# A change to a kernel

A Trainium2 kernel in Tile for eight cores. Each change is traced through the code before it is run; then its result is given, and at the end why.

## The inputs

From the reference program:

~~~python
kernel_name = 'mk_decoder_preln_d1_seqx_r8_758483'
~~~

The reference program's inputs, by name, type and shape, before any split over the cores:

~~~text
x: bfloat16 [16, 56, 128]
ctx_768: bfloat16 [16, 1500, 96]
L0_attn_W_qkv: bfloat16 [128, 384]
L0_attn_b_qkv: bfloat16 [384]
L0_attn_W_out: bfloat16 [128, 128]
L0_attn_b_out: bfloat16 [128]
L0_xattn_Wq: bfloat16 [128, 1024]
L0_xattn_Wkv: bfloat16 [96, 2048]
L0_xattn_Wproj: bfloat16 [1024, 128]
L0_xattn_bproj: bfloat16 [128]
L0_ffn_gate_w: bfloat16 [8, 128]
L0_ffn_ln_gamma: bfloat16 [128]
L0_ffn_ln_beta: bfloat16 [128]
L0_ffn_fc1s: bfloat16 [8, 512, 128]
L0_ffn_b1s: bfloat16 [8, 512]
L0_ffn_fc2s: bfloat16 [8, 128, 512]
L0_ffn_b2s: bfloat16 [8, 128]
~~~

## The kernel

This version passes the check below.

~~~python
import numpy as np
import ml_dtypes
import concourse.bass as bass
from concourse import mybir
F32 = mybir.dt.float32
BF = mybir.dt.bfloat16
FH = mybir.dt.float16
ALU = mybir.AluOpType
ACTF = mybir.ActivationFunctionType
AX = mybir.AxisListType
ENG = mybir.EngineType
EPS = 1e-5
ALL = [list(range(8))]
TIE = 2.0 ** -37
def input_shard_spec():
    m = ("core_a", "core_b", "hbm")
    return {
        "x": (m, None, None),
        "ctx_768": (m, None, None),
        "L0_xattn_Wq": (None, m),
        "L0_xattn_Wproj": (m, None),
        "L0_ffn_fc1s": (m, None, None),
        "L0_ffn_fc2s": (m, None, None),
        "L0_ffn_b1s": (m, None),
    }
def _consts():
    p = np.arange(128)
    c = np.zeros((128, 24), np.float32)
    for j in range(4):
        c[:, j] = ((p // 8) % 4 == j)
    c[:, 4] = p < 127
    c[:, 5] = p == 127
    c[:, 6] = p % 64 < 56
    for e in range(8):
        c[:, 8 + e] = ((p < 24) & (p % 8 == e)) | (p == 56) | (p == 57)
        c[:, 16 + e] = -1.0 * ((p >= 32) & (p < 56) & ((p - 32) % 8 == e))
    t = np.arange(896)
    idx = np.stack([-(t // 128) * 128 * TIE, -(t % 128) * TIE]).astype(ml_dtypes.bfloat16)
    own = np.zeros((8, 2, 128), np.float32)
    for r in range(8):
        i = 112 * r + np.where(p < 64, np.minimum(p, 55), 56 + np.minimum(p - 64, 55))
        own[r, 0], own[r, 1] = (i // 128) * 128 * TIE, (i % 128) * TIE
    own = np.repeat(own[:, :, None, :], 8, axis=2).astype(ml_dtypes.bfloat16)
    eo = np.zeros((128, 2, 56), np.float16)
    for b in range(2):
        for s in range(56):
            eo[64 * b + s, s % 2, 28 * b + s // 2] = 1
    return c, idx, own, eo
def kernel(tc, ins, outs):
    nc = tc.nc
    V, S, G, T, SY = nc.vector, nc.scalar, nc.gpsimd, nc.tensor, nc.sync
    out = outs[0]
    ins = {k: v[tuple(slice(None) for _ in v.shape)] for k, v in ins.items()}
    cnp, inp, onp, enp = _consts()
    ctab = nc.inline_tensor(cnp, name="ctab")
    itab = nc.inline_tensor(inp, name="itab")
    otab = nc.inline_tensor(onp, name="otab")
    etab = nc.inline_tensor(enp.reshape(128, 112), name="etab")
    with tc.sbuf_pool(name="sb", bufs=1) as sb, tc.psum_pool(name="ps", bufs=1) as ps, \
            tc.manual_schedule(engines={ENG.PE, ENG.DVE, ENG.Activation, ENG.SP, ENG.Pool}):
        def t(shape, dt, name, tag=None, bufs=None):
            return sb.tile(shape, dt, name=name, tag=tag or name, bufs=bufs or 1)
        def psS(name, shape=(128, 2, 512), dt=F32):
            return ps.tile(list(shape), dt, name=name, tag="S", bufs=2)
        def psO(i, name, shape=(128, 512), dt=F32):
            return ps.tile(list(shape), dt, name=name, tag=f"O{i}", bufs=1)
        def psM(shape, dt, name):
            return ps.tile(shape, dt, name=name, tag="M", bufs=2)
        def gather(dst, src):
            with tc.collective(replica_groups=ALL, shared_outs=[dst], sems=1) as cc:
                (rv,) = cc.sems
                cc.remote_dma_broadcast_einops(dst, src, remote_sem=rv, repeat="R p f -> S p R f")
                cc.wait_inc(rv, 16, acquire=[dst])
        xs = t([128, 128], BF, "xs")
        xflat = ins["x"].rearrange("b s d -> (b s) d")
        V.memset(xs[96:128, :], 0.0)
        SY.dma_start(xs[0:64, :], xflat[0:64])
        S.dma_start(xs[64:120, :], xflat[56:112])
        cst = t([128, 24], F32, "cst")
        SY.dma_start(cst[:], ctab[:, :])
        wqkv = t([128, 384], BF, "wqkv")
        S.dma_start(wqkv[:], ins["L0_attn_W_qkv"][:, :])
        wq2 = t([128, 128], BF, "wq2")
        SY.dma_start(wq2[:], ins["L0_xattn_Wq"][:, :])
        wp2 = t([128, 128], BF, "wp2")
        SY.dma_start(wp2[:], ins["L0_xattn_Wproj"][:, :])
        S.preload_act_table(ACTF.Exp)
        ident = t([128, 128], BF, "ident")
        V.memset(ident[:], 1.0)
        rows = t([3, 128], BF, "rows")
        rowp = t([1, 256], BF, "rowp")
        G.affine_select(out=ident[:], in_=ident[:], pattern=[[-1, 128]], compare_op=ALU.is_equal, fill=0.0, base=0, channel_multiplier=1)
        G.dma_start(rows[:], ins["L0_attn_b_qkv"].rearrange("(a b) -> a b", a=3))
        y1 = [t([125, 12, 97], BF, f"y{b}") for b in range(2)]
        G.memset(y1[0][:, :, 96:97], 1.0)
        P1 = t([128, 904], BF, "P1")
        G.memset(P1[:, 896:904], 1.0)
        pid = G.partition_id()
        identh = t([128, 128], FH, "identh")
        mhalf = t([128, 1], F32, "mhalf")
        V.memset(mhalf[:], -0.5)
        ones1 = t([1, 128], BF, "ones1")
        V.memset(ones1[:], 1.0)
        v9 = t([128, 16, 9], FH, "v9")
        V.memset(v9[:], 0.0)
        V.memset(v9[0:56, :, 8:9], 1.0)
        V.memset(v9[64:120, :, 8:9], 1.0)
        oT = t([96, 16, 2, 64], FH, "oT")
        V.memset(oT[:, :, :, 56:64], 0.0)
        V.tensor_copy(identh[:], ident[:])
        wout = t([128, 128], BF, "wout")
        ysrc = [ins["ctx_768"][b].rearrange("(p t) c -> p t c", t=12) for b in range(2)]
        SY.dma_start(y1[0][0:112, :, 0:96], ysrc[0][0:112])
        SY.dma_start(y1[0][112:125, :, 0:96], ysrc[0][112:125])
        SY.dma_start(wout[:], ins["L0_attn_W_out"][:, :])
        f1 = t([128, 4, 128], BF, "f1")
        SY.dma_start(f1[:], ins["L0_ffn_fc1s"][0].rearrange("(c p) d -> p c d", p=128))
        f2 = t([128, 512], BF, "f2")
        SY.dma_start(f2[:], ins["L0_ffn_fc2s"][0])
        rows2 = t([2, 128], BF, "rows2")
        SY.dma_start(rows2[0:1, :], ins["L0_ffn_ln_gamma"].unsqueeze(0))
        SY.dma_start(rows2[1:2, :], ins["L0_ffn_ln_beta"].unsqueeze(0))
        g8 = t([8, 128], BF, "g8")
        SY.dma_start(g8[:], ins["L0_ffn_gate_w"][:, :])
        b1r = t([1, 512], BF, "b1r")
        SY.dma_start(b1r[:], ins["L0_ffn_b1s"])
        wk2 = t([96, 128], BF, "wk2")
        wv2 = t([96, 128], BF, "wv2")
        def norm(src, tag):
            st = t([128, 6], F32, tag + "st")
            mv = t([128, 2], F32, tag + "mv")
            ve = t([128, 1], F32, tag + "ve")
            rs = t([128, 1], F32, tag + "rs")
            V.bn_stats(st[:], src)
            V.bn_aggr(mv[:], st[:])
            V.tensor_scalar(ve[:], mv[:, 1:2], EPS, None, op0=ALU.add)
            G.tensor_tensor(rs[:], ve[:], mhalf[:], ALU.pow)
            xn = t([128, 128], FH, tag + "xn")
            V.tensor_scalar(xn[:], src, mv[:, 0:1], rs[:], op0=ALU.subtract, op1=ALU.mult)
            return xn
        xn = norm(xs[:], "l1")
        G.dma_start(wk2[:], ins["L0_xattn_Wkv"][:, bass.ds(pid * 128, 128)])
        G.dma_start(wv2[:], ins["L0_xattn_Wkv"][:, bass.ds(pid * 128 + 1024, 128)])
        G.dma_start(rowp[:, 0:128], ins["L0_attn_b_out"].unsqueeze(0))
        G.dma_start(rowp[:, 128:256], ins["L0_xattn_bproj"].unsqueeze(0))
        pr = psS("pr", (128, 3), BF)
        T.transpose(pr[:], rows[:], ident[0:3, 0:3])
        cols = t([128, 5], F32, "cols")
        S.copy(cols[:, 0:3], pr[:])
        cq = t([128, 1], F32, "cq")
        S.activation(cq[:], cols[:, 0:1], ACTF.Copy, scale=cst[:, 3:4])
        pt = psM([128, 128], FH, "pt1")
        T.transpose(pt[:], xn[:], identh[:])
        xnT = t([128, 128], FH, "xnT")
        V.tensor_copy(xnT[:], pt[:])
        pq_ = psM([128, 128], F32, "pq_")
        T.matmul(pq_[:], lhsT=wqkv[:, 0:128], rhs=xnT[:], start=True, stop=True)
        pk_ = psO(0, "pk_", (128, 128))
        T.matmul(pk_[:], lhsT=wqkv[:, 128:256], rhs=xnT[:], start=True, stop=True)
        pq2 = psO(1, "pq2", (128, 128))
        T.matmul(pq2[:], lhsT=wqkv[:, 0:128], rhs=xnT[:], start=True, stop=True)
        pv = psM([128, 128], F32, "pv")
        T.matmul(pv[:], lhsT=xnT[:], rhs=wqkv[:, 256:384], start=True, stop=True)
        qm = t([128, 3, 128], FH, "qm")
        qm3 = t([128, 128], FH, "qm3")
        kT = t([128, 128], FH, "kT")
        V.scalar_tensor_tensor(out=qm[:], in0=pq_[:].unsqueeze(1).to_broadcast([128, 3, 128]), scalar=cols[:, 0:1],
                               in1=cst[:, 0:3].unsqueeze(2).to_broadcast([128, 3, 128]), op0=ALU.add, op1=ALU.mult)
        S.activation(kT[:], pk_[:], ACTF.Identity, bias=cols[:, 1:2])
        S.activation(qm3[:], pq2[:], ACTF.Identity, scale=cst[:, 3:4], bias=cq[:])
        V.tensor_scalar(v9[:, :, 0:8], pv[:].rearrange("p (h d) -> p h d", d=8), cst[:, 6:7], None, op0=ALU.mult)
        for half in range(2):
            s1 = psS(f"s1{half}")
            for g2 in range(2):
                g = half * 2 + g2
                gr = slice(32 * g, 32 * g + 32)
                for b in range(2):
                    T.matmul(s1[64 * b:64 * b + 64, g2, 0:168].rearrange("p (j q) -> p j q", j=3),
                             lhsT=kT[gr, 64 * b:64 * b + 64], rhs=qm[gr, :, 64 * b:64 * b + 56], start=True, stop=True)
                    T.matmul(s1[64 * b:64 * b + 64, g2, 168:224],
                             lhsT=kT[gr, 64 * b:64 * b + 64], rhs=qm3[gr, 64 * b:64 * b + 56], start=True, stop=True)
            S.activation(P1[:, half * 448:half * 448 + 448].rearrange("p (g c) -> p g c", g=2), s1[:, :, 0:224], ACTF.Exp)
        pw = psM([128, 3, 128], BF, "pw")
        T.transpose(pw[:, 0, :], wq2[:], ident[:])
        T.transpose(pw[:, 1, 0:96], wk2[:], ident[0:96, 0:96])
        T.transpose(pw[:, 2, 0:96], wv2[:], ident[0:96, 0:96])
        wT = t([128, 3, 128], BF, "wT")
        V.tensor_copy(wT[:, 0, :], pw[:, 0, :])
        V.tensor_copy(wT[:, 1:3, 0:96], pw[:, 1:3, 0:96])
        pam = [psO(i, f"pam{i}") for i in range(2)]
        aw = t([128, 2, 96], FH, "aw")
        mw = t([96, 2, 128], FH, "mw")
        for i in range(2):
            r = slice(64 * i, 64 * i + 64)
            T.matmul(pam[i][:, 0:96], lhsT=wT[r, 0, :], rhs=wT[r, 1, 0:96], start=True, stop=True)
        for i in range(2):
            r = slice(64 * i, 64 * i + 64)
            T.matmul(pam[i][0:96, 128:256], lhsT=wT[r, 2, 0:96], rhs=wp2[r, :], start=True, stop=True)
        V.tensor_copy(aw[:, 0, :], pam[0][:, 0:96])
        V.tensor_copy(aw[:, 1, :], pam[1][:, 0:96])
        S.copy(mw[:, 0, :], pam[0][0:96, 128:256])
        S.copy(mw[:, 1, :], pam[1][0:96, 128:256])
        awa = t([128, 8, 192], FH, "awa")
        mwa = t([96, 8, 256], FH, "mwa")
        gather(awa[:], aw[:].rearrange("p a c -> p (a c)"))
        gather(mwa[:], mw[:].rearrange("p a c -> p (a c)"))
        G.memset(y1[1][:, :, 95:97], 1.0)
        SY.dma_start(y1[1][0:112, :, 0:96], ysrc[1][0:112])
        SY.dma_start(y1[1][112:125, :, 0:96], ysrc[1][112:125])
        o1 = psM([128, 16, 9], F32, "o1")
        for h in range(16):
            for b in range(2):
                T.matmul(o1[64 * b:64 * b + 64, h, :], lhsT=P1[64 * b:64 * b + 64, h * 56:h * 56 + 64],
                         rhs=v9[64 * b:64 * b + 64, h, :], start=True, stop=True)
        yT = [t([96, 12, 128], BF, f"yT{b}") for b in range(2)]
        def ytrans(b, eng):
            py = psS(f"py{b}", (96, 2, 8, 128), BF)
            for k in range(12):
                T.transpose(py[:, k // 6, k % 6, 0:125], y1[b][:, k, 0:96], ident[0:125, 0:125])
            (eng.copy if eng is S else eng.tensor_copy)(yT[b][:, :, 0:125].rearrange("p (a k) c -> p a k c", a=2), py[:, :, 0:6, 0:125])
        ytrans(0, S)
        rc1 = t([128, 16], F32, "rc1")
        V.reciprocal(rc1[:], o1[:, :, 8])
        on1 = t([128, 16, 8], FH, "on1")
        V.tensor_tensor(on1[:], o1[:, :, 0:8], rc1[:].unsqueeze(2).to_broadcast([128, 16, 8]), ALU.mult)
        pa = psM([128, 128], FH, "pa")
        T.transpose(pa[:], on1[:].rearrange("p h d -> p (h d)"), identh[:])
        aT = t([128, 128], FH, "aT")
        V.tensor_scalar(aT[:], pa[:], cols[:, 2:3], float(1.0 / np.sqrt(128.0)), op0=ALU.add, op1=ALU.mult)
        po = psM([128, 128], F32, "po")
        T.matmul(po[:], lhsT=ones1[:], rhs=rowp[:, 0:128], start=True, stop=False)
        T.matmul(po[:], lhsT=aT[:], rhs=wout[:], start=False, stop=True)
        x1 = t([128, 128], F32, "x1")
        V.tensor_tensor(x1[:], po[:], xs[:], ALU.add)
        C1 = t([128, 128], FH, "C1")
        G.affine_select(out=C1[:], in_=ident[:], pattern=[[0, 128]], compare_op=ALU.not_equal, fill=-1.0, base=-127, channel_multiplier=1)
        identf = t([128, 128], F32, "identf")
        G.tensor_copy(identf[:], ident[:])
        e127 = t([1, 128], BF, "e127")
        G.memset(e127[:], 0.0)
        G.memset(e127[:, 127:128], 1.0)
        xn2 = norm(x1[:], "l2")
        LW = t([128, 128], FH, "LW")
        fT = t([128, 1024], FH, "fT")
        fraw = t([128, 512], BF, "fraw")
        fw = t([128, 8, 1024], FH, "fw")
        pf = psS("pf", (128, 2, 1024), BF)
        for c in range(4):
            T.transpose(pf[:, 0, 128 * c:128 * c + 128], f1[:, c, :], ident[:])
        for c in range(4):
            T.transpose(pf[:, 1, 128 * c:128 * c + 128], f2[:, 128 * c:128 * c + 128], ident[:])
        S.copy(fraw[:], pf[:, 0, 0:512])
        S.copy(fT[:, 512:1024], pf[:, 1, 0:512])
        pr2 = psO(0, "pr2", (128, 2), BF)
        T.transpose(pr2[:], rows2[:], ident[0:2, 0:2])
        S.copy(cols[:, 3:5], pr2[:])
        gm = t([8, 1], F32, "gm")
        gc = t([8, 128], F32, "gc")
        gT = t([128, 8], F32, "gT")
        pt2 = psM([128, 128], FH, "pt2")
        T.transpose(pt2[:], xn2[:], identh[:])
        xn2T = t([128, 128], FH, "xn2T")
        V.tensor_copy(xn2T[:], pt2[:])
        ytrans(1, S)
        qT = [[t([96, 448], FH, f"qT{b}{i}") for i in range(2)] for b in range(2)]
        for b in range(2):
            for i in range(2):
                pq = psM([96, 448], F32, f"pq{b}{i}") if b == 0 else psO(i, f"pq{b}{i}", (96, 448))
                for k in range(8):
                    h = 8 * i + k
                    T.matmul(pq[:, k * 56:k * 56 + 56], lhsT=awa[:, h // 2, 96 * (h % 2):96 * (h % 2) + 96],
                             rhs=xn2T[:, 64 * b:64 * b + 56], start=True, stop=True)
                if b == 0 and i == 1:
                    S.copy(qT[b][i][:], pq[:])
                else:
                    V.tensor_copy(qT[b][i][:], pq[:])
        V.tensor_scalar(LW[:], C1[:], cols[:, 3:4], None, op0=ALU.mult)
        V.tensor_copy(LW[:, 127:128], cols[:, 4:5])
        b2r = t([1, 1024], BF, "b2r")
        SY.dma_start(b2r[:], ins["L0_ffn_b2s"].rearrange("e d -> (e d)").unsqueeze(0))
        EO = t([128, 112], FH, "EO")
        SY.dma_start(EO[:], etab[:, :])
        spa = t([64, 8, 112], BF, "spa")
        G.memset(spa[0:32], 0.0)
        G.memset(spa[32:64], 1.0)
        SY.dma_start(spa[56:58].rearrange("p r f -> p (r f)"), itab[:, :])
        sel = t([64, 8, 128], BF, "sel")
        G.tensor_copy(sel[:], cst[0:64, 8:16].unsqueeze(2).to_broadcast([64, 8, 128]))
        G.dma_start(sel[58:60].rearrange("p a b -> p (a b)"), otab[bass.ds(pid, 1)].rearrange("r i e f -> (r i) (e f)"))
        EF = t([128, 112], F32, "EF")
        G.tensor_copy(EF[:], EO[:])
        hs = [t([128, 4, 2, 64], FH, f"hs{i}") for i in range(3)]
        for i in range(3):
            G.memset(hs[i][:, :, :, 56:64], 0.0)
        def side(i):
            if i == 3:
                pf3 = psM([128, 512], F32, "pf3")
                T.matmul(pf3[:], lhsT=LW[:], rhs=fraw[:], start=True, stop=False)
                T.matmul(pf3[:], lhsT=e127[:], rhs=b1r[:], start=False, stop=True)
                V.tensor_copy(fT[:, 0:512], pf3[:])
                gather(fw[:], fT[:])
                V.reduce_sum(gm[:], g8[:], axis=AX.X)
                V.tensor_scalar(gm[:], gm[:], 1.0 / 128.0, None, op0=ALU.mult)
                V.tensor_scalar(gc[:], g8[:], gm[:], None, op0=ALU.subtract)
            elif i == 6:
                pgc = psM([128, 8], F32, "pgc")
                T.transpose(pgc[:], gc[:], identf[0:8, 0:8])
                V.tensor_copy(gT[:], pgc[:])
        on = [t([128, 7, 96], FH, f"on{b}") for b in range(2)]
        rc = [[t([128, 4 - i], F32, f"rc{b}{i}") for i in range(2)] for b in range(2)]
        oo = {}
        Ps = {}
        def smm(b, k):
            s2 = psS(f"s2{b}_{k}")
            for i in range(2):
                T.matmul(s2[0:125, i, 0:448], lhsT=yT[b][:, k, 0:125], rhs=qT[b][i][:], start=True, stop=True)
            P = t([125, 896], BF, f"P{b}_{k}", tag="P", bufs=6)
            S.activation(P[:].rearrange("p (a c) -> p a c", a=2), s2[0:125, :, 0:448], ACTF.Exp, scale=0.125)
            Ps[b, k] = P
        def pvmm(b, k):
            if k == 0:
                oo[b] = [psO(i, f"oo{b}{i}") for i in range(2)]
            P = Ps.pop((b, k))
            for j in range(7):
                bank, col = (0, j) if j < 4 else (1, j - 4)
                T.matmul(oo[b][bank][:, col * 97:col * 97 + 97], lhsT=P[:, 128 * j:128 * j + 128], rhs=y1[b][:, k, :],
                         start=(k == 0 and j in (0, 4)), stop=(k == 11), skip_group_check=True)
        def normalize(b):
            for i, lo, n in ((0, 0, 4), (1, 4, 3)):
                o3 = oo[b][i][:, 0:97 * n].rearrange("p (j c) -> p j c", c=97)
                V.reciprocal(rc[b][i][:], o3[:, :, 96])
                V.tensor_tensor(on[b][:, lo:lo + n, :], o3[:, :, 0:96], rc[b][i][:].unsqueeze(2).to_broadcast([128, n, 96]), ALU.mult)
        pend = []
        for i in range(24):
            b, k = divmod(i, 12)
            smm(b, k)
            pend.append((b, k))
            lag = 2 if i < 12 else 4
            while len(pend) > lag:
                pvmm(*pend.pop(0))
                if pend[0] == (1, 0):
                    normalize(0)
            side(i)
        for bk in pend:
            pvmm(*bk)
        S.preload_act_table(ACTF.Gelu_apprx_tanh)
        pot0 = psM([96, 896], FH, "pot0")
        for j in range(7):
            T.transpose(pot0[:, 128 * j:128 * j + 128], on[0][:, j, :], identh[:])
        S.copy(oT[:, :, 0, 0:56], pot0[:].rearrange("p (h s) -> p h s", s=56))
        normalize(1)
        pota = psM([96, 512], FH, "pota")
        for j in range(4):
            T.transpose(pota[:, 128 * j:128 * j + 128], on[1][:, j, :], identh[:])
        V.tensor_copy(oT[:, 0:9, 1, 0:56], pota[:, 0:504].rearrange("p (h s) -> p h s", s=56))
        potb = psS("potb", (96, 512), FH)
        for j in range(3, 7):
            T.transpose(potb[:, 128 * j - 384:128 * j - 256], on[1][:, j, :], identh[:])
        S.copy(oT[:, 9:16, 1, 0:56], potb[:, 120:512].rearrange("p (h s) -> p h s", s=56))
        px = psM([128, 128], F32, "px")
        T.matmul(px[:], lhsT=ones1[:], rhs=rowp[:, 128:256], start=True, stop=False)
        for h in range(16):
            T.matmul(px[:], lhsT=oT[:, h].rearrange("p b s -> p (b s)"), rhs=mwa[:, h // 2, 128 * (h % 2):128 * (h % 2) + 128], start=False, stop=(h == 15))
        x2 = t([128, 128], F32, "x2")
        V.tensor_tensor(x2[:], px[:], x1[:], ALU.add)
        pxt = psM([128, 128], F32, "pxt")
        T.transpose(pxt[:], x2[:], identf[:])
        x2T = t([128, 128], F32, "x2T")
        S.copy(x2T[:], pxt[:])
        st3 = t([128, 6], F32, "st3")
        mv3 = t([128, 2], F32, "mv3")
        V.bn_stats(st3[:], x2[:])
        V.bn_aggr(mv3[:], st3[:])
        ve3 = t([128, 2], F32, "ve3")
        V.tensor_scalar(ve3[:, 0:1], mv3[:, 1:2], EPS, None, op0=ALU.add)
        V.tensor_scalar(ve3[:, 1:2], mv3[:, 1:2], 1.0 + EPS, EPS * EPS, op0=ALU.mult, op1=ALU.add)
        rs3 = t([128, 2], F32, "rs3")
        G.tensor_tensor(rs3[:], ve3[:], mhalf[:].to_broadcast([128, 2]), ALU.pow)
        pg = psM([128, 8], F32, "pg")
        T.matmul(pg[:], lhsT=x2T[:], rhs=gT[:], start=True, stop=True)
        oe = [psO(i, f"oe{i}") for i in range(2)]
        for i in range(2):
            T.matmul(oe[i][:], lhsT=ones1[:], rhs=b2r[:, 512 * i:512 * i + 512], start=True, stop=False, skip_group_check=True)
        v3 = t([128, 3, 8], F32, "v3")
        th = t([128, 8], F32, "th")
        S.activation(th[:], pg[:], ACTF.Tanh, scale=rs3[:, 0:1])
        z = t([128, 128], FH, "z")
        V.tensor_scalar(z[:], x2[:], mv3[:, 0:1], rs3[:, 1:2], op0=ALU.subtract, op1=ALU.mult)
        pz = psM([128, 128], FH, "pz")
        T.transpose(pz[:], z[:], identh[:])
        zT = t([128, 128], FH, "zT")
        S.activation(zT[:], pz[:], ACTF.Identity, scale=cst[:, 4:5], bias=cst[:, 5:6])
        V.tensor_scalar(v3[:, 0, :], th[:], 1.0, 0.5, op0=ALU.add, op1=ALU.mult)
        vb = v3[:].rearrange("p a e -> p (a e)").bitcast(BF).rearrange("p (n two) -> p n two", two=2)[:, :, 1]
        V.tensor_tensor(v3[:, 1, :], v3[:, 0, :], vb[:, 0:8], ALU.subtract)
        V.tensor_tensor(v3[:, 2, :], v3[:, 1, :], vb[:, 8:16], ALU.subtract)
        psp = psM([64, 128], BF, "psp")
        T.transpose(psp[0:24, :], vb, ident[:])
        T.transpose(psp[32:56, :], vb, ident[:])
        spT = t([64, 128], BF, "spT")
        V.tensor_copy(spT[0:24, 0:112].rearrange("p (b s) -> p b s", b=2), psp[0:24, :].rearrange("p (b s) -> p b s", b=2)[:, :, 0:56])
        gather(spa[0:24], spT[0:24, 0:112])
        V.tensor_copy(spT[32:56, :], psp[32:56, :])
        for e in range(8):
            V.tensor_scalar(sel[32:56, e, :], spT[32:56, :], cst[32:56, 16 + e:17 + e], None, op0=ALU.mult)
        u = t([128, 128], F32, "u")
        xu = t([128, 128], F32, "xu")
        V.tensor_scalar(u[:], x2[:], mv3[:, 0:1], rs3[:, 0:1], op0=ALU.subtract, op1=ALU.mult)
        V.tensor_tensor(xu[:], x2[:], u[:], ALU.add)
        Ev = t([128, 8, 112], FH, "Ev")
        for e in range(8):
            G.tensor_scalar(Ev[:, e, :], EO[:], v3[:, 0, e:e + 1], None, op0=ALU.mult)
        oes = [t([128, 4, 128], FH, f"oes{i}") for i in range(2)]
        zv = zT[:].rearrange("p (b s) -> p b s", b=2)[:, :, 0:56]
        def fc1(e):
            ph = psM([128, 448], F32, f"ph{e}")
            for c in range(4):
                T.matmul(ph[:, 112 * c:112 * c + 112].rearrange("p (b s) -> p b s", b=2),
                         lhsT=fw[:, e, 128 * c:128 * c + 128], rhs=zv, start=True, stop=True)
            S.activation(hs[e % 3][:, :, :, 0:56], ph[:].rearrange("p (c b s) -> p c b s", b=2, s=56), ACTF.Gelu_apprx_tanh)
        def fc2(e):
            for c in range(4):
                T.matmul(oe[e // 4][:, (e % 4) * 128:(e % 4) * 128 + 128], lhsT=hs[e % 3][:, c].rearrange("p b s -> p (b s)"),
                         rhs=fw[:, e, 512 + 128 * c:640 + 128 * c], start=False, stop=(c == 3), skip_group_check=True)
        rank = [t([128, 1], F32, f"rank{e}") for e in range(8)]
        dw = [t([128, 112], FH, f"dw{e}") for e in range(8)]
        acts = (4, 6)
        dds = {}
        def dmm(e):
            dds[e] = psS(f"dd{e}")
            for i in range(2):
                T.matmul(dds[e][:, i, 0:448], lhsT=sel[:, e, :], rhs=spa[:, 4 * i:4 * i + 4, :], start=True, stop=True)
        def rk(e):
            dd = dds.pop(e)
            act = e in acts
            jk = t([128, 2, 448], BF, f"jk{e}", tag="jka" if act else "jkv", bufs=1)
            if act:
                S.activation(jk[:], dd[:, :, 0:448], ACTF.Sign, accum_out=rank[e][:])
            else:
                V.tensor_scalar(jk[:], dd[:, :, 0:448], 0.0, None, op0=ALU.is_gt, op1=ALU.add, accum_out=rank[e][:])
        def weigh(e):
            V.scalar_tensor_tensor(out=dw[e][:], in0=rank[e][:].to_broadcast([128, 112]), scalar=-672.0 if e in acts else 111.5,
                                   in1=Ev[:, e, :], op0=ALU.is_lt, op1=ALU.mult)
        for e in range(5):
            fc1(e)
            if e >= 1:
                fc2(e - 1)
        dmm(0)
        rk(0)
        dmm(1)
        rk(1)
        V.tensor_copy(oes[0][:], oe[0][:].rearrange("p (e d) -> p e d", e=4))
        fc1(5)
        fc2(4)
        fc1(6)
        fc2(5)
        dmm(2)
        rk(2)
        fc1(7)
        fc2(6)
        fc2(7)
        S.copy(oes[1][:], oe[1][:].rearrange("p (e d) -> p e d", e=4))
        weigh(0)
        weigh(1)
        dmm(3)
        rk(3)
        dmm(4)
        rk(4)
        res = [psM([56, 128], F32, f"res{i}") for i in range(2)]
        for i in range(2):
            T.matmul(res[i][:], lhsT=EF[:, 56 * i:56 * i + 56], rhs=xu[:], start=True, stop=False, skip_group_check=True)
        def comb(e, stop=False):
            for i in range(2):
                T.matmul(res[i][:], lhsT=dw[e][:, 56 * i:56 * i + 56], rhs=oes[e // 4][:, e % 4, :], start=False, stop=stop, skip_group_check=True)
        comb(0)
        comb(1)
        weigh(2)
        weigh(3)
        dmm(5)
        rk(5)
        dmm(6)
        rk(6)
        comb(2)
        comb(3)
        weigh(4)
        dmm(7)
        rk(7)
        weigh(5)
        weigh(6)
        comb(4)
        comb(5)
        comb(6)
        weigh(7)
        comb(7, True)
        ro = t([56, 256], BF, "ro")
        V.tensor_copy(ro[:, 0:128], res[0][:])
        S.copy(ro[:, 128:256], res[1][:])
        every = t([56, 8, 256], BF, "every")
        gather(every[:], ro[:])
        ov = out.rearrange("(r b) s e -> r (b s e)", r=8).rearrange("r (p f) -> p r f", f=256)
        SY.dma_start(ov, every[:])
~~~

## The check

Each version is built for the chip and then run in the instruction-level simulator with its race detector on. The run must end, and the outputs must be finite and agree with the reference within bounds. A version can fail by a data race, a semaphore race, a deadlock, NaN or inf, wrong values, a read of memory that it has not written, or a refusal by the build. The simulator fills memory that was never written with NaN and refuses most reads of bytes that still belong to an earlier tile. Tile gives a tile its slot at its first write; tiles of one tag take their slots in the order in which the code first writes them, while other ready work may be reordered; a deadlock over slots is found when the kernel is built.

## Change 1, to the kernel above

~~~diff
--- before.py
+++ after.py
@@ -74,6 +74,11 @@
         xs = t([128, 128], BF, "xs")
         xflat = ins["x"].rearrange("b s d -> (b s) d")
         V.memset(xs[96:128, :], 0.0)
+        wz = t([128, 512], BF, "wz")
+        V.memset(wz[:], 0.0)
+        def warm(dst, n, cols=512):
+            for _ in range(n):
+                T.matmul(dst[:, 0:cols], lhsT=wz[:, 0:128], rhs=wz[:, 0:cols], start=True, stop=True)
         SY.dma_start(xs[0:64, :], xflat[0:64])
         S.dma_start(xs[64:120, :], xflat[56:112])
         cst = t([128, 24], F32, "cst")
@@ -126,6 +131,7 @@
         SY.dma_start(b1r[:], ins["L0_ffn_b1s"])
         wk2 = t([96, 128], BF, "wk2")
         wv2 = t([96, 128], BF, "wv2")
+        G.dma_start(wk2[:], ins["L0_xattn_Wkv"][:, bass.ds(pid * 128, 128)])
         def norm(src, tag):
             st = t([128, 6], F32, tag + "st")
             mv = t([128, 2], F32, tag + "mv")
@@ -139,20 +145,23 @@
             V.tensor_scalar(xn[:], src, mv[:, 0:1], rs[:], op0=ALU.subtract, op1=ALU.mult)
             return xn
         xn = norm(xs[:], "l1")
-        G.dma_start(wk2[:], ins["L0_xattn_Wkv"][:, bass.ds(pid * 128, 128)])
         G.dma_start(wv2[:], ins["L0_xattn_Wkv"][:, bass.ds(pid * 128 + 1024, 128)])
         G.dma_start(rowp[:, 0:128], ins["L0_attn_b_out"].unsqueeze(0))
         G.dma_start(rowp[:, 128:256], ins["L0_xattn_bproj"].unsqueeze(0))
+        w0 = psS("w0")[:, 0, :]
+        warm(w0, 5)
         pr = psS("pr", (128, 3), BF)
         T.transpose(pr[:], rows[:], ident[0:3, 0:3])
         cols = t([128, 5], F32, "cols")
         S.copy(cols[:, 0:3], pr[:])
         cq = t([128, 1], F32, "cq")
         S.activation(cq[:], cols[:, 0:1], ACTF.Copy, scale=cst[:, 3:4])
+        warm(w0, 4)
         pt = psM([128, 128], FH, "pt1")
         T.transpose(pt[:], xn[:], identh[:])
         xnT = t([128, 128], FH, "xnT")
         V.tensor_copy(xnT[:], pt[:])
+        warm(w0, 1, 256)
         pq_ = psM([128, 128], F32, "pq_")
         T.matmul(pq_[:], lhsT=wqkv[:, 0:128], rhs=xnT[:], start=True, stop=True)
         pk_ = psO(0, "pk_", (128, 128))
@@ -169,6 +178,7 @@
         S.activation(kT[:], pk_[:], ACTF.Identity, bias=cols[:, 1:2])
         S.activation(qm3[:], pq2[:], ACTF.Identity, scale=cst[:, 3:4], bias=cq[:])
         V.tensor_scalar(v9[:, :, 0:8], pv[:].rearrange("p (h d) -> p h d", d=8), cst[:, 6:7], None, op0=ALU.mult)
+        warm(w0, 3)
         for half in range(2):
             s1 = psS(f"s1{half}")
             for g2 in range(2):
@@ -180,58 +190,53 @@
                     T.matmul(s1[64 * b:64 * b + 64, g2, 168:224],
                              lhsT=kT[gr, 64 * b:64 * b + 64], rhs=qm3[gr, 64 * b:64 * b + 56], start=True, stop=True)
             S.activation(P1[:, half * 448:half * 448 + 448].rearrange("p (g c) -> p g c", g=2), s1[:, :, 0:224], ACTF.Exp)
-        pw = psM([128, 3, 128], BF, "pw")
+        w1 = psO(1, "w1")
+        warm(w1, 3)
+        o1 = psM([128, 16, 9], F32, "o1")
+        for h in range(16):
+            for b in range(2):
+                T.matmul(o1[64 * b:64 * b + 64, h, :], lhsT=P1[64 * b:64 * b + 64, h * 56:h * 56 + 64],
+                         rhs=v9[64 * b:64 * b + 64, h, :], start=True, stop=True)
+        py0 = psS("py0", (96, 2, 8, 128), BF)
+        def y0t(lo, hi):
+            for k in range(lo, hi):
+                T.transpose(py0[:, k // 6, k % 6, 0:125], y1[0][:, k, 0:96], ident[0:125, 0:125])
+        pw = psM([128, 2, 128], BF, "pw")
         T.transpose(pw[:, 0, :], wq2[:], ident[:])
         T.transpose(pw[:, 1, 0:96], wk2[:], ident[0:96, 0:96])
-        T.transpose(pw[:, 2, 0:96], wv2[:], ident[0:96, 0:96])
         wT = t([128, 3, 128], BF, "wT")
-        V.tensor_copy(wT[:, 0, :], pw[:, 0, :])
-        V.tensor_copy(wT[:, 1:3, 0:96], pw[:, 1:3, 0:96])
+        S.copy(wT[:, 0:2, :], pw[:])
+        y0t(0, 4)
+        rc1 = t([128, 16], F32, "rc1")
+        V.reciprocal(rc1[:], o1[:, :, 8])
+        on1 = t([128, 16, 8], FH, "on1")
+        V.tensor_tensor(on1[:], o1[:, :, 0:8], rc1[:].unsqueeze(2).to_broadcast([128, 16, 8]), ALU.mult)
         pam = [psO(i, f"pam{i}") for i in range(2)]
         aw = t([128, 2, 96], FH, "aw")
         mw = t([96, 2, 128], FH, "mw")
         for i in range(2):
             r = slice(64 * i, 64 * i + 64)
             T.matmul(pam[i][:, 0:96], lhsT=wT[r, 0, :], rhs=wT[r, 1, 0:96], start=True, stop=True)
-        for i in range(2):
-            r = slice(64 * i, 64 * i + 64)
-            T.matmul(pam[i][0:96, 128:256], lhsT=wT[r, 2, 0:96], rhs=wp2[r, :], start=True, stop=True)
-        V.tensor_copy(aw[:, 0, :], pam[0][:, 0:96])
-        V.tensor_copy(aw[:, 1, :], pam[1][:, 0:96])
-        S.copy(mw[:, 0, :], pam[0][0:96, 128:256])
-        S.copy(mw[:, 1, :], pam[1][0:96, 128:256])
+            S.copy(aw[:, i, :], pam[i][:, 0:96])
         awa = t([128, 8, 192], FH, "awa")
         mwa = t([96, 8, 256], FH, "mwa")
         gather(awa[:], aw[:].rearrange("p a c -> p (a c)"))
-        gather(mwa[:], mw[:].rearrange("p a c -> p (a c)"))
         G.memset(y1[1][:, :, 95:97], 1.0)
         SY.dma_start(y1[1][0:112, :, 0:96], ysrc[1][0:112])
         SY.dma_start(y1[1][112:125, :, 0:96], ysrc[1][112:125])
-        o1 = psM([128, 16, 9], F32, "o1")
-        for h in range(16):
-            for b in range(2):
-                T.matmul(o1[64 * b:64 * b + 64, h, :], lhsT=P1[64 * b:64 * b + 64, h * 56:h * 56 + 64],
-                         rhs=v9[64 * b:64 * b + 64, h, :], start=True, stop=True)
-        yT = [t([96, 12, 128], BF, f"yT{b}") for b in range(2)]
-        def ytrans(b, eng):
-            py = psS(f"py{b}", (96, 2, 8, 128), BF)
-            for k in range(12):
-                T.transpose(py[:, k // 6, k % 6, 0:125], y1[b][:, k, 0:96], ident[0:125, 0:125])
-            (eng.copy if eng is S else eng.tensor_copy)(yT[b][:, :, 0:125].rearrange("p (a k) c -> p a k c", a=2), py[:, :, 0:6, 0:125])
-        ytrans(0, S)
-        rc1 = t([128, 16], F32, "rc1")
-        V.reciprocal(rc1[:], o1[:, :, 8])
-        on1 = t([128, 16, 8], FH, "on1")
-        V.tensor_tensor(on1[:], o1[:, :, 0:8], rc1[:].unsqueeze(2).to_broadcast([128, 16, 8]), ALU.mult)
         pa = psM([128, 128], FH, "pa")
         T.transpose(pa[:], on1[:].rearrange("p h d -> p (h d)"), identh[:])
         aT = t([128, 128], FH, "aT")
         V.tensor_scalar(aT[:], pa[:], cols[:, 2:3], float(1.0 / np.sqrt(128.0)), op0=ALU.add, op1=ALU.mult)
+        y0t(4, 8)
         po = psM([128, 128], F32, "po")
         T.matmul(po[:], lhsT=ones1[:], rhs=rowp[:, 0:128], start=True, stop=False)
         T.matmul(po[:], lhsT=aT[:], rhs=wout[:], start=False, stop=True)
         x1 = t([128, 128], F32, "x1")
         V.tensor_tensor(x1[:], po[:], xs[:], ALU.add)
+        y0t(8, 12)
+        yT = [t([96, 12, 128], BF, f"yT{b}") for b in range(2)]
+        S.copy(yT[0][:, :, 0:125].rearrange("p (a k) c -> p a k c", a=2), py0[:, :, 0:6, 0:125])
         C1 = t([128, 128], FH, "C1")
         G.affine_select(out=C1[:], in_=ident[:], pattern=[[0, 128]], compare_op=ALU.not_equal, fill=-1.0, base=-127, channel_multiplier=1)
         identf = t([128, 128], F32, "identf")
@@ -244,13 +249,21 @@
         fT = t([128, 1024], FH, "fT")
         fraw = t([128, 512], BF, "fraw")
         fw = t([128, 8, 1024], FH, "fw")
+        pwv = psM([128, 128], BF, "pwv")
+        T.transpose(pwv[:, 0:96], wv2[:], ident[0:96, 0:96])
+        V.tensor_copy(wT[:, 2, 0:96], pwv[:, 0:96])
         pf = psS("pf", (128, 2, 1024), BF)
         for c in range(4):
             T.transpose(pf[:, 0, 128 * c:128 * c + 128], f1[:, c, :], ident[:])
         for c in range(4):
             T.transpose(pf[:, 1, 128 * c:128 * c + 128], f2[:, 128 * c:128 * c + 128], ident[:])
+        pmm = [psO(i, f"pmm{i}") for i in range(2)]
+        for i in range(2):
+            r = slice(64 * i, 64 * i + 64)
+            T.matmul(pmm[i][0:96, 0:128], lhsT=wT[r, 2, 0:96], rhs=wp2[r, :], start=True, stop=True)
+            S.copy(mw[:, i, :], pmm[i][0:96, 0:128])
+        gather(mwa[:], mw[:].rearrange("p a c -> p (a c)"))
         S.copy(fraw[:], pf[:, 0, 0:512])
-        S.copy(fT[:, 512:1024], pf[:, 1, 0:512])
         pr2 = psO(0, "pr2", (128, 2), BF)
         T.transpose(pr2[:], rows2[:], ident[0:2, 0:2])
         S.copy(cols[:, 3:5], pr2[:])
@@ -261,7 +274,6 @@
         T.transpose(pt2[:], xn2[:], identh[:])
         xn2T = t([128, 128], FH, "xn2T")
         V.tensor_copy(xn2T[:], pt2[:])
-        ytrans(1, S)
         qT = [[t([96, 448], FH, f"qT{b}{i}") for i in range(2)] for b in range(2)]
         for b in range(2):
             for i in range(2):
@@ -274,6 +286,8 @@
                     S.copy(qT[b][i][:], pq[:])
                 else:
                     V.tensor_copy(qT[b][i][:], pq[:])
+            if b == 0:
+                V.tensor_copy(fT[:, 512:1024], pf[:, 1, 0:512])
         V.tensor_scalar(LW[:], C1[:], cols[:, 3:4], None, op0=ALU.mult)
         V.tensor_copy(LW[:, 127:128], cols[:, 4:5])
         b2r = t([1, 1024], BF, "b2r")
@@ -293,7 +307,13 @@
         for i in range(3):
             G.memset(hs[i][:, :, :, 56:64], 0.0)
         def side(i):
-            if i == 3:
+            if i in (4, 6):
+                lo = 0 if i == 4 else 6
+                py = psM([96, 6, 128], BF, f"py1{lo}")
+                for k in range(lo, lo + 6):
+                    T.transpose(py[:, k - lo, 0:125], y1[1][:, k, 0:96], ident[0:125, 0:125])
+                V.tensor_copy(yT[1][:, lo:lo + 6, 0:125], py[:, :, 0:125])
+            elif i == 5:
                 pf3 = psM([128, 512], F32, "pf3")
                 T.matmul(pf3[:], lhsT=LW[:], rhs=fraw[:], start=True, stop=False)
                 T.matmul(pf3[:], lhsT=e127[:], rhs=b1r[:], start=False, stop=True)
@@ -302,7 +322,7 @@
                 V.reduce_sum(gm[:], g8[:], axis=AX.X)
                 V.tensor_scalar(gm[:], gm[:], 1.0 / 128.0, None, op0=ALU.mult)
                 V.tensor_scalar(gc[:], g8[:], gm[:], None, op0=ALU.subtract)
-            elif i == 6:
+            elif i == 8:
                 pgc = psM([128, 8], F32, "pgc")
                 T.transpose(pgc[:], gc[:], identf[0:8, 0:8])
                 V.tensor_copy(gT[:], pgc[:])
@@ -314,12 +334,12 @@
             s2 = psS(f"s2{b}_{k}")
             for i in range(2):
                 T.matmul(s2[0:125, i, 0:448], lhsT=yT[b][:, k, 0:125], rhs=qT[b][i][:], start=True, stop=True)
-            P = t([125, 896], BF, f"P{b}_{k}", tag="P", bufs=6)
+            P = t([125, 896], BF, f"P{b}_{k}", tag="P", bufs=5)
             S.activation(P[:].rearrange("p (a c) -> p a c", a=2), s2[0:125, :, 0:448], ACTF.Exp, scale=0.125)
             Ps[b, k] = P
         def pvmm(b, k):
             if k == 0:
-                oo[b] = [psO(i, f"oo{b}{i}") for i in range(2)]
+                oo[b] = [psO(i, f"oo{b}{i}") if b == 0 else psM([128, 512], F32, f"oo{b}{i}") for i in range(2)]
             P = Ps.pop((b, k))
             for j in range(7):
                 bank, col = (0, j) if j < 4 else (1, j - 4)
@@ -335,7 +355,7 @@
             b, k = divmod(i, 12)
             smm(b, k)
             pend.append((b, k))
-            lag = 2 if i < 12 else 4
+            lag = 2
             while len(pend) > lag:
                 pvmm(*pend.pop(0))
                 if pend[0] == (1, 0):
@@ -344,15 +364,18 @@
         for bk in pend:
             pvmm(*bk)
         S.preload_act_table(ACTF.Gelu_apprx_tanh)
-        pot0 = psM([96, 896], FH, "pot0")
+        pot0 = psO(0, "pot0", (96, 896), FH)
         for j in range(7):
             T.transpose(pot0[:, 128 * j:128 * j + 128], on[0][:, j, :], identh[:])
         S.copy(oT[:, :, 0, 0:56], pot0[:].rearrange("p (h s) -> p h s", s=56))
+        w2 = psS("w2")[:, 0, :]
+        warm(w2, 2)
         normalize(1)
-        pota = psM([96, 512], FH, "pota")
+        pota = psO(1, "pota", (96, 512), FH)
         for j in range(4):
             T.transpose(pota[:, 128 * j:128 * j + 128], on[1][:, j, :], identh[:])
         V.tensor_copy(oT[:, 0:9, 1, 0:56], pota[:, 0:504].rearrange("p (h s) -> p h s", s=56))
+        warm(w2, 1)
         potb = psS("potb", (96, 512), FH)
         for j in range(3, 7):
             T.transpose(potb[:, 128 * j - 384:128 * j - 256], on[1][:, j, :], identh[:])
@@ -376,11 +399,12 @@
         V.tensor_scalar(ve3[:, 1:2], mv3[:, 1:2], 1.0 + EPS, EPS * EPS, op0=ALU.mult, op1=ALU.add)
         rs3 = t([128, 2], F32, "rs3")
         G.tensor_tensor(rs3[:], ve3[:], mhalf[:].to_broadcast([128, 2]), ALU.pow)
-        pg = psM([128, 8], F32, "pg")
+        pg = psS("pg", (128, 8))
         T.matmul(pg[:], lhsT=x2T[:], rhs=gT[:], start=True, stop=True)
         oe = [psO(i, f"oe{i}") for i in range(2)]
         for i in range(2):
             T.matmul(oe[i][:], lhsT=ones1[:], rhs=b2r[:, 512 * i:512 * i + 512], start=True, stop=False, skip_group_check=True)
+        warm(w2, 4)
         v3 = t([128, 3, 8], F32, "v3")
         th = t([128, 8], F32, "th")
         S.activation(th[:], pg[:], ACTF.Tanh, scale=rs3[:, 0:1])
@@ -424,7 +448,7 @@
                          rhs=fw[:, e, 512 + 128 * c:640 + 128 * c], start=False, stop=(c == 3), skip_group_check=True)
         rank = [t([128, 1], F32, f"rank{e}") for e in range(8)]
         dw = [t([128, 112], FH, f"dw{e}") for e in range(8)]
-        acts = (4, 6)
+        acts = (3, 5, 7)
         dds = {}
         def dmm(e):
             dds[e] = psS(f"dd{e}")
@@ -441,55 +465,57 @@
         def weigh(e):
             V.scalar_tensor_tensor(out=dw[e][:], in0=rank[e][:].to_broadcast([128, 112]), scalar=-672.0 if e in acts else 111.5,
                                    in1=Ev[:, e, :], op0=ALU.is_lt, op1=ALU.mult)
-        for e in range(5):
-            fc1(e)
-            if e >= 1:
-                fc2(e - 1)
+        def comb(e, stop=False):
+            for i in range(2):
+                T.matmul(res[i][:], lhsT=dw[e][:, 56 * i:56 * i + 56], rhs=oes[e // 4][:, e % 4, :], start=False, stop=stop, skip_group_check=True)
+        fc1(0)
+        fc1(1)
+        fc2(0)
+        fc1(2)
+        fc2(1)
+        fc1(3)
         dmm(0)
         rk(0)
+        fc2(2)
+        fc1(4)
         dmm(1)
         rk(1)
-        V.tensor_copy(oes[0][:], oe[0][:].rearrange("p (e d) -> p e d", e=4))
+        fc2(3)
+        weigh(0)
         fc1(5)
+        S.copy(oes[0][:], oe[0][:].rearrange("p (e d) -> p e d", e=4))
         fc2(4)
-        fc1(6)
-        fc2(5)
         dmm(2)
         rk(2)
+        fc1(6)
+        weigh(1)
+        fc2(5)
         fc1(7)
         fc2(6)
+        dmm(4)
+        rk(4)
+        weigh(2)
+        dmm(3)
+        rk(3)
         fc2(7)
         S.copy(oes[1][:], oe[1][:].rearrange("p (e d) -> p e d", e=4))
-        weigh(0)
-        weigh(1)
-        dmm(3)
-        rk(3)
-        dmm(4)
-        rk(4)
         res = [psM([56, 128], F32, f"res{i}") for i in range(2)]
         for i in range(2):
             T.matmul(res[i][:], lhsT=EF[:, 56 * i:56 * i + 56], rhs=xu[:], start=True, stop=False, skip_group_check=True)
-        def comb(e, stop=False):
-            for i in range(2):
-                T.matmul(res[i][:], lhsT=dw[e][:, 56 * i:56 * i + 56], rhs=oes[e // 4][:, e % 4, :], start=False, stop=stop, skip_group_check=True)
-        comb(0)
-        comb(1)
-        weigh(2)
-        weigh(3)
+        dmm(6)
+        rk(6)
+        weigh(4)
         dmm(5)
         rk(5)
-        dmm(6)
-        rk(6)
-        comb(2)
-        comb(3)
-        weigh(4)
+        weigh(3)
+        for e in (0, 1, 2, 4, 3):
+            comb(e)
+        weigh(6)
         dmm(7)
         rk(7)
+        comb(6)
         weigh(5)
-        weigh(6)
-        comb(4)
         comb(5)
-        comb(6)
         weigh(7)
         comb(7, True)
         ro = t([56, 256], BF, "ro")
~~~

### Trace

**Step 1. Hunks in order.**
- `wz` [128, 512] bf16 is new and zeroed, with helper `warm`.
- The `wk2` DMA moves ahead of `norm`.
- `w0` (tag S) is new, with warm runs of 5, 4, 1 and 3.
- `w1` (tag O1) is new. `o1` moves up, `py0` (S) is filled in three parts, and `pw` shrinks to [128, 2, 128] with one `S.copy` into `wT[:, 0:2, :]`.
- `pwv` (M) and `pmm` (O0, O1) take over the `wv2` path, and the `mwa` gather moves later.
- The `fT[:, 512:1024]` copy moves to V inside the `qT` loop.
- `side` gains `py1` tiles (M) at 4 and 6; `pf3` moves to 5 and `pgc` to 8.
- P has 5 buffers, lag is always 2, and `oo[1]` goes to tag M.
- `pot0` and `pota` go to O0 and O1; `w2` and `pg` go to S.
- The expert tail is reordered with `acts = (3, 5, 7)`.

**Step 2. Space and first warm runs.** `wz` adds 1024 bytes per partition, while P loses one buffer of 896 × 2 = 1792 bytes, so SBUF does not grow by much. Banks: S takes 2 × 2, O0 and O1 one each, M two; that is 8, unchanged. `warm(w0, 5)` writes 512 fp32, exactly one 2 KiB bank, which is the limit the Trainium skill's PSUM page gives for one matmul. Its operands come from `V.memset(wz[:], 0.0)`.

**Step 3. Can the S tiles `w0` and `pr` block `s10`?** `w0` and `pr` hold the two S slots. The last use of `w0` is `warm(w0, 3)`, before `s10` is first written, and `pr` is released by `S.copy(cols[:, 0:3], pr[:])`. `s10` and `s11` therefore get slots. `py0` follows after an Exp has read an `s1` tile.

**Step 4. `wk2` moved.** `pid` is set earlier, by `pid = G.partition_id()`, and the tile `wk2` exists on the line above the DMA. Its reader, the transpose into `pw`, is far later.

**Step 5. The O1 chain.** `pq2`, `w1`, `pam[1]`, `pmm[1]`, `pq11` and `oo01` follow one another. `pq2` is read into `qm3` before `w1` needs the slot; `w1` has no reader and ends with its third matmul.

**Step 6. The new `pw`.** Writers:
- `T.transpose(pw[:, 0, :], wq2[:], ident[:])` writes columns 0 to 127 of row 0.
- `T.transpose(pw[:, 1, 0:96], wk2[:], ident[0:96, 0:96])` writes columns 0 to 95 of row 1, since `wk2` has 96 partitions.

Reader: `S.copy(wT[:, 0:2, :], pw[:])`, which takes all of 2 × 128 columns. In bf16, row 1 columns 96 to 127 are elements 224 to 255, bytes 448 to 511 of each partition. Does any line write them as part of `pw`? Neither transpose does, and no memset of `pw` exists. The 96-element output is even with unit step, so no paired half-word spills past column 95.

**Step 7. What lies in those bytes?** Tag M runs `pt1`, `pq_`, `pv`, `o1`, `pw`. `pq_` and `pv` are each [128, 128] fp32, 512 bytes, and one of them was in either slot; `o1` covers 576 bytes. Whichever slot `pw` gets, bytes 448 to 511 last belonged to an earlier tile. The old code read only `pw[:, 1:3, 0:96]`, so it never touched the gap. Could later use excuse the read? The matmul takes `wT[r, 1, 0:96]`, so the stale values in `wT[:, 1, 96:128]` never reach an output. The copy itself still reads the bytes, and that read is what is refused.

**Step 8. Other partial reads.** `yT[0]` is copied from `py0[:, :, 0:6, 0:125]`, and `y0t(0, 4)`, `(4, 8)`, `(8, 12)` write all of k = 0 to 11 at 0:125. `pwv` is read at 0:96 as written. `pmm` is read at `[0:96, 0:128]` as written. `py1` is read at `py[:, :, 0:125]`, which its six transposes wrote. The gap is peculiar to `pw`.

**Step 9. Main loop.** `yT[1]` is complete after `side(6)`; its first read is at i = 12. At i = 13 the pop is (0, 11), and `pend[0] == (1, 0)` runs `normalize(0)`. At i = 14 `pvmm(1, 0)` takes both M slots; the last M use in `side` is `pgc` at i = 8. At the end two entries drain. `normalize(1)` frees M before `px`.

**Step 10. Does `pg` deadlock against `w2`?** `w2` holds one S slot until `warm(w2, 4)`, which PE issues after `pg`. `potb` holds the other and is freed by `S.copy(oT[:, 9:16, 1, 0:56], potb[:, 120:512]...)`. Slots come from a free pool, so `pg` takes the one that `potb` left; no cycle forms.

**Step 11. Expert tail.** `hs` rotates by 3: fc1(3) comes after fc2(0), fc1(4) after fc2(1), fc1(5) after fc2(2), fc1(6) after fc2(3), fc1(7) after fc2(4). `oes[0]` is copied after fc2(3). `res` takes both M slots after `ph7`, and no M tile follows it. Experts 3, 5 and 7 use Sign in `rk` and -672.0 in `weigh`, both keyed on `acts`. `comb` visits 0, 1, 2, 4, 3, 6, 5, 7, each after its `weigh`.

**Step 12. Weighing.** No build cycle or illegal operand was found ahead of the copy. The ScalarE copy of the whole of `pw` reads 32 columns per partition that this tile never wrote, on every schedule. The forecast is a refused read of stale PSUM bytes at that line. A pass would require the simulator to tolerate those dead columns.

Verdict before the run: it reads memory that it has not written, or goes out of bounds (chance of passing: 4 in 100).

### Result

The version read memory that it had not written, or went out of bounds.

~~~text
concourse.bass_interp.WorkerFailure: Worker process crashed during simulation: 1 (exit code 1), 2 (exit code 1), 3 (exit code 1), 4 (exit code 1), 5 (exit code 1), 6 (exit code 1), 7 (exit code 1), 8 (exit code 1)
Worker 1 raised RuntimeError: Attempt to read data for psum tensor pw_270 (id: 13) accessed memory that's potentially conflicting with
- pv_200 (line 68, id: 7)
(The other workers' errors are in this exception's `raised`, and on stderr.)
~~~

## Trying a fix

Steps 6 and 7 found this fault. The message's `pw_270` is their `pw`, and `pv_200`, made at line 68, is the earlier M tile whose bytes 448 to 511 the ScalarE copy of `pw[:]` still reads. A repair can read only the 96 written columns of row 1; no reader needs the rest.

~~~diff
--- before.py
+++ after.py
@@ -206,5 +206,6 @@
         T.transpose(pw[:, 1, 0:96], wk2[:], ident[0:96, 0:96])
         wT = t([128, 3, 128], BF, "wT")
-        S.copy(wT[:, 0:2, :], pw[:])
+        S.copy(wT[:, 0, :], pw[:, 0, :])
+        S.copy(wT[:, 1, 0:96], pw[:, 1, 0:96])
         y0t(0, 4)
         rc1 = t([128, 16], F32, "rc1")
~~~

Each of the two copies now reads exactly what one transpose wrote, and the products read only `wT[r, 0, :]` and `wT[r, 1, 0:96]`. Nothing new is allocated, and both copies stay on ScalarE ahead of the `aw` copies. The other partial PSUM reads match their writers. What remains is a later fault that the stopped run hid: the M tiles of `oo[1]` or the reordered expert tail; both trace clean. Chance of passing: 89 in 100.

The patched version passed the check.

The pass confirms that, with `pw[:]` no longer read whole, no other fault stopped this version in the simulator; it was not run on a chip. The patch cures the fault by leaving out the unwritten columns, and gives up the single merged copy. The forecast's "the products read only" fits the `pam` products; those of `pmm` read `wT[r, 2, 0:96]`. No other place needs mending.

## Why change 1 failed

The deciding rule, that most reads of bytes still owned by an earlier tile are refused, comes from the check and is borne out by the failing run.

The earlier kernel was protected by copying `pw[:, 0, :]` and `pw[:, 1:3, 0:96]` separately, which are just the columns that its transposes wrote.

On a chip the stale values would land in `wT[:, 1, 96:128]`, which no line reads: the matmul takes `wT[r, 1, 0:96]`, and the third row is written separately. By the code only the checker objects; a chip was not run.

The trace in hindsight. Steps 6 and 7 decided it.

Step 7 left the owner open with "one of them was in either slot". The message settles it: `pw`, fifth, took the slot of `pv`, third. At that point the other slot held `o1`.

Step 5 stands: the code writes those six O1 tiles in that order. Two details are inexact and change nothing. Step 4 puts the tile `wk2` on the line above the DMA, but that line makes `wv2` and `wk2` is made one line earlier. Step 7 says that the old code read only `pw[:, 1:3, 0:96]`, but it also read the fully written `pw[:, 0, :]`.

The result settles that dead columns are not tolerated, the doubt in step 12. The crash came during simulation, so the build, where a deadlock over slots is found, had accepted the slots of steps 9 and 10. Whether the failing run got as far as the lines of steps 9 to 11 is not shown; the patched version keeps those lines and passed with them.

To carry over. When several slice copies out of a PSUM tile are merged into one whole-tile copy, compare the columns written under that tile's name with the columns read; a gap is a read of bytes that the tile has not written, and the check refuses it where they still belong to an earlier tile of the slot, even if nothing later uses the values.
